# A change to a kernel

A Trainium2 kernel in raw Bass. Each change is traced through the code before it is run; then its result is given, and at the end why.

## The inputs

From the reference program:

~~~python
kernel_name = 'mk_adaln_d1_jaxref_r8_cde214'
_drawn_inputs = setup_inputs
def setup_inputs(seed: int=0):
    np.random.seed(seed)
    _w = jnp.asarray
    def _L0_attn_setup():
        import math
        import jax, jax.numpy as jnp
        import numpy as np
        N_HEADS = 16
        D_EMBED = 128
        key = jax.random.key(seed)
        ks = jax.random.split(key, 5)
        b, l, d = (2, 256, D_EMBED)
        return {'x': jax.random.normal(ks[0], (b, l, d), dtype=jnp.float32), 'w_in': jax.random.normal(ks[1], (3 * d, d), dtype=jnp.float32) * 0.02, 'b_in': jax.random.normal(ks[2], (3 * d,), dtype=jnp.float32) * 0.02, 'w_out': jax.random.normal(ks[3], (d, d), dtype=jnp.float32) * 0.02, 'b_out': jax.random.normal(ks[4], (d,), dtype=jnp.float32) * 0.02}
    _L0_attn_in = _L0_attn_setup()
    def _L0_ffn_setup():
        import jax, jax.numpy as jnp
        import numpy as np
        B, S, D, E, F = (2, 256, 128, 14, 256)
        key = jax.random.key(seed)
        k = jax.random.split(key, 4)
        h = jax.random.normal(k[0], (B, S, D), dtype=jnp.float32)
        router_w = jax.random.normal(k[1], (D, E), dtype=jnp.float32) * 0.02
        w1 = jax.random.uniform(k[2], (E, D, F), dtype=jnp.float32, minval=-1.0, maxval=1.0) * float(np.sqrt(6.0 / D))
        w2 = jax.random.uniform(k[3], (E, F, D), dtype=jnp.float32, minval=-1.0, maxval=1.0) * float(np.sqrt(6.0 / F))
        b1 = jnp.zeros((E, F), dtype=jnp.float32)
        b2 = jnp.zeros((E, D), dtype=jnp.float32)
        return {'h': h, 'router_w': router_w, 'w1': w1, 'b1': b1, 'w2': w2, 'b2': b2}
    _L0_ffn_in = _L0_ffn_setup()
    _L0_c = _w((lambda *s: np.random.randn(*s).astype(np.float32) * 0.05)(32, 128))
    _L0_wmod = _w((lambda *s: np.random.randn(*s).astype(np.float32) * 0.05)(128, 6 * 128) * 128 ** (-0.5))
    _d = {'L0_attn_x': _L0_attn_in['x'], 'L0_attn_w_in': _L0_attn_in['w_in'], 'L0_attn_b_in': _L0_attn_in['b_in'], 'L0_attn_w_out': _L0_attn_in['w_out'], 'L0_attn_b_out': _L0_attn_in['b_out'], 'L0_ffn_router_w': _L0_ffn_in['router_w'], 'L0_ffn_w1': _L0_ffn_in['w1'], 'L0_ffn_b1': _L0_ffn_in['b1'], 'L0_ffn_w2': _L0_ffn_in['w2'], 'L0_ffn_b2': _L0_ffn_in['b2'], 'L0_c': _L0_c, 'L0_wmod': _L0_wmod}
    _x0 = _d['L0_attn_x']
    _d['L0_attn_x'] = jax.random.normal(jax.random.fold_in(jax.random.key(seed), 1), (32, 256, 128), dtype=_x0.dtype)
    del _x0
    return _d
def setup_inputs(seed=0):
    import zlib
    import numpy as np
    out = dict(_drawn_inputs(seed))
    spreads = {'L0_ffn_b1': (0.0, 2.0), 'L0_ffn_b2': (0.0, 2.0)}
    factors = {'L0_attn_w_in': 4.175, 'L0_attn_b_in': 8.0, 'L0_attn_w_out': 4.152, 'L0_attn_b_out': 8.0}
    for name, (base, spread) in spreads.items():
        noise = np.random.default_rng([zlib.crc32(name.encode()), seed]).standard_normal(out[name].shape)
        drawn = base * np.exp(spread * noise) if base else spread * noise
        out[name] = jnp.asarray(drawn.astype(out[name].dtype))
    for name, factor in factors.items():
        out[name] = (out[name] * factor).astype(out[name].dtype)
    return out
~~~

## The kernel

This version passes the check below. Parts that the changes do not touch are left out, as marked.

~~~python
from contextlib import ExitStack
import concourse.bass as bass
from concourse import mybir
from concourse.alu_op_type import AluOpType as ALU
F32 = mybir.dt.float32
BF16 = mybir.dt.bfloat16
I32 = mybir.dt.int32
ACT = mybir.ActivationFunctionType
AX_X = mybir.AxisListType.X
ds = bass.ds
P = 128
D = 128
B = 32
L = 256
LT = L // P
T = B * LT
NTOK = B * L
H = 16
DH = D // H
E = 14
# ... lines 21 to 28 left out
Q_PART = [0, 1, 2, 0, 1, 0]
K_PART = [0, 0, 0, 1, 1, 2]
# ... lines 31 to 33 left out
PAD_AT = E * ROOM
H2, X2, GW, ID = 0, D, 2 * D, 3 * D
ROW = 3 * D + 1
NO_TOKEN = float(1 << 20)
SLOTS = 16
NT = T + E - 1
# ... lines 40 to 45 left out
MODROWS = 5
MOD_GA, MOD_BIAS, MOD_SCALE, MOD_SHIFT, MOD_GB = range(MODROWS)
def need(eng, sem, value):
    if isinstance(value, int) and value <= 0:
        return
    eng.wait_ge(sem, value)
class Steps:
    def __init__(self, eng, sem, held):
        self.eng, self.sem, self.held, self.n = eng, sem, held, 0
    def then(self, ins):
        self.after(self.did(ins))
    def did(self, ins):
        self.n += 1
        ins.then_inc(self.sem, 1)
        return self.n
    def after(self, n, plain=False):
# ... lines 62 to 66 left out
class Batch:
    def __init__(self, n):
        self.n = n
    def there(self):
        return 0 <= self.n < B
    def ago(self, j):
        return Batch(self.n - j)
    def slot(self, ring):
        return self.n % ring
    def earlier(self, ring):
# ... lines 77 to 84 stand in the diff
    drain()
def in_range(j):
# ... lines 87 to 90 left out
def build_adaln_attention_moe(nc, x, w_qkv, b_qk, b_v, w_out, b_out, router_w, w1x, w2, b2, c_t, wmod,
                              ident, before, expert_row, first_row, tile_numbers, token_numbers, out):
    with ExitStack() as ctx:
        def sb(name, shape, dt=F32):
            return ctx.enter_context(nc.sbuf_tensor(name, shape, dt))
        def ps(name, shape, dt=F32):
            return ctx.enter_context(nc.psum_tensor(name, shape, dt))
        def sem(name):
            return ctx.enter_context(nc.semaphore(name))
        def dram(name, shape, dt=F32):
# ... lines 101 to 103 left out
        table = dram("table", (PAD_AT + P, ROW))
        x_tiles = x.rearrange("b (t p) d -> p (b t) d", p=P)
        out_rows = out.rearrange("b l d -> (b l) d")
        ident_s = sb("ident_s", [P, P])
        before_s = sb("before_s", [P, P], BF16)
        before_f = sb("before_f", [P, P])
        ones_s = sb("ones_s", [P, P], BF16)
        w_qkv_s = sb("w_qkv_s", [P, 3, D])
        w_qk_s = sb("w_qk_s", [P, 2, D])
# ... lines 113 to 121 left out
        expert_s = sb("expert_s", [P, 3, E])
# ... lines 123 to 128 left out
        shift_a = sb("shift_a", [P, B])
        scale_a = sb("scale_a", [P, B])
        minus_half = sb("minus_half", [P, 2 * LT])
        eps_s = sb("eps_s", [P, 2 * LT])
        gelu_first = sb("gelu_first", [P, 2])
        batch_s = sb("batch_s", [P, LT], I32)
        pad_tile = sb("pad_tile", [P, ROW])
        x_s = sb("x_s", [P, T, D])
# ... lines 137 to 141 left out
        mv = sb("mv", [P, 2, LT, 2])
        rstd = sb("rstd", [P, 2, 2 * LT])
# ... lines 144 to 150 stand in the diff
        neg_max = sb("neg_max", [P, 2, LT * H])
        exp_sum = sb("exp_sum", [P, 2, LT * H])
        inverse = sb("inverse", [P, LT * H])
        att = sb("att", [P, LT, D])
        att_t = sb("att_t", [P, L])
        mod_b = [sb(f"mod_b{r}", [P, MODROWS, D]) for r in range(RING_MOD)]
        w_gated = sb("w_gated", [P, D])
# ... lines 158 to 173 stand in the diff
        count_i = sb("count_i", [P, 2, E], I32)
        tile_no = sb("tile_no", [NT, 2])
        x_room = x_s[:, :, :].rearrange("p t d -> p (t d)")
# ... lines 177 to 194 left out
        side_b = ps("side_b", [P, 512])
        xhat_p = side_a[:, 0:L]
        att_p = side_a[:, 0:L]
        v_p = side_a[:, L:2 * L]
# ... lines 199 to 206 stand in the diff
        map_out = [side_a[0:1, n * NT:n * NT + NT] for n in range(2)]
        turned = [scores[:, 2, m * 512:m * 512 + P] for m in range(2)]
# ... lines 209 to 242 left out
        rstd_ready = sem("rstd_ready")
        centred = sem("centred")
        xhat1_ready = sem("xhat1_ready")
# ... lines 246 to 248 left out
        qk_done = sem("qk_done")
# ... lines 250 to 260 left out
        v_done = sem("v_done")
# ... lines 262 to 266 left out
        xhat2_ready = sem("xhat2_ready")
        h2_ready = sem("h2_ready")
# ... lines 269 to 274 stand in the diff
        ranked = sem("ranked")
        counted = sem("counted")
# ... lines 277 to 283 stand in the diff
        rows_loaded = [sem(f"rows_loaded{s}") for s in range(SLOTS)]
        x_turned = sem("x_turned")
# ... lines 286 to 316 left out
        def load_stacks_by(eng, p, sides):
            for side in sides:
                to, part_of = ((q_stack, Q_PART), (k_stack, K_PART))[side]
# ... lines 320 to 323 left out
        def _(sp):
# ... lines 325 to 367 left out
            def pad_front(b):
                for e in PADS_AT.get(b.n, ()):
                    sp.dma_start(table[ROOM * e:ROOM * e + P, :], pad_tile[:, :]).then_inc(pad_stored, 16)
            def iteration(b):
                load_late(b)
                r = b.slot(RING_MOD)
                sp.dma_start(mod_b[r][:, :, :], mod_rows[ds(b.n, 1), :].broadcast_to([P, MODROWS * D])).then_inc(mod_b_loaded[r], 16)
                if b.ago(-2).there():
                    store_parts(b.ago(-2))
                    sp.wait_ge(scored, PAIRS * b.n + PAIRS)
                    load_stacks_by(sp, b.slot(2), (0, 1))
                pad_front(b)
# ... lines 380 to 387 stand in the diff
                need(sp, out_stored[s], 16 * turn)
                sp.dma_start(rows_in[s][:, :], table[ds(rows_of_turn[s], P), :]).then_inc(rows_loaded[s], 16)
            over_tiles(load, 0)
            for s in range(SLOTS):
                sp.wait_ge(out_stored[s], 16 * len(range(s, NT, SLOTS)))
        @block.gpsimd
        def _(pool):
            steps = Steps(pool, pool_steps, pool_held)
            pool.memset(ones_s[:, :], 1.0).then_inc(consts_set, 1)
            pool.memset(minus_half[:, :], -0.5).then_inc(consts_set, 1)
            pool.memset(eps_s[:, :], EPS).then_inc(consts_set, 1)
            pool.memset(one_hot[:, :, :], 0.0).then_inc(consts_set, 1)
            pool.memset(batch_s[:, :], L).then_inc(consts_set, 1)
            pool.memset(pad_tile[:, 0:ID], 0.0).then_inc(pad_set, 1)
            pool.memset(pad_tile[:, ID:ROW].bitcast(I32), int(NO_TOKEN)).then_inc(pad_set, 1)
# ... lines 403 to 405 left out
            def mod_row(b, r):
                return mod_b[b.slot(RING_MOD)][:, r:r + 1, :].broadcast_to([P, LT, D])
            def root(count):
                pool.wait_ge(stats, count)
# ... lines 410 to 422 stand in the diff
                def each_head(v):
                    return v.rearrange("p (n o) -> p n o", o=1).broadcast_to([P, LT * H, DH])
                pool.tensor_tensor(att[:, :, :].rearrange("p t (h d) -> p (t h) d", d=DH), each_head(exp_sum[:, b.slot(2), :]),
                                   each_head(inverse[:, :]), ALU.mult).then_inc(att_ready, 1)
            def gate(b):
                pool.wait_ge(mod_b_loaded[b.slot(RING_MOD)], 16 * b.earlier(RING_MOD) + 16)
                need(pool, projected, b.n)
                pool.tensor_tensor(w_gated[:, :], w_out_s[:, :], mod_b[b.slot(RING_MOD)][:, MOD_GA, :], ALU.mult).then_inc(gated, 1)
# ... lines 431 to 457 stand in the diff
            normalise_x(Batch(1))
            root(3)
# ... lines 460 to 462 left out
            def iteration(b):
                root(b.n + 4)
# ... lines 465 to 471 stand in the diff
                    split_by(pool, steps, b.ago(-2))
                if b.ago(1).there():
# ... lines 474 to 492 stand in the diff
                pool.indirect_dma_start(out_rows, bass.IndirectOffsetOnAxis(ap=rows_in[s][:, ID:ROW].bitcast(I32), axis=0),
                                        out_s[s][:, :], None, bounds_check=NTOK - 1, oob_is_err=False).then_inc(out_stored[s], 16)
            over_tiles(store, 0)
        @block.scalar
        def _(act):
            act.dma_start(wmod_s[:, 0:2 * D], wmod[:, 0:2 * D]).then_inc(wmod_loaded, 16)
            act.dma_start(ident_s[:, :], ident).then_inc(w_qk_loaded, 16)
            act.wait_ge(c_loaded, 16)
            act.activation(silu_s[:, 0, :], c_s[:, :], ACT.Exp, scale=-1.0).then_inc(exp_c, 1)
# ... lines 502 to 511 left out
                last.then_inc(exped, 1)
            def take_att(b):
# ... lines 514 to 537 stand in the diff
            act.dma_start(tile_no[:, :], tile_numbers).then_inc(w_in_loaded, 16)
            act.dma_start(token_id[:, :], token_numbers).then_inc(w_in_loaded, 16)
            act.dma_start(next_row[:, :], first_row.broadcast_to([P, E])).then_inc(w_in_loaded, 16)
            first = [parts[:, 0, side, :, :] for side in range(2)]
            act.wait_ge(b_taken, 1)
            act.wait_ge(first_q_done, 1)
            act.activation(first[0][:, 0, :], first_qk[0], ACT.Identity, bias=b_qk_s[:, 1, 0:1]).then_inc(first_high, 1)
            act.wait_ge(qk_done, 1)
            act.activation(first[1][:, 0, :], first_qk[1], ACT.Identity, bias=b_qk_s[:, 1, 1:2]).then_inc(first_high, 1)
            act.wait_ge(first_rest, 1)
            act.copy(first[0][:, 1, :], rest[:, 0, :]).then_inc(first_middle, 1)
# ... lines 549 to 571 left out
        def _(pe):
# ... lines 573 to 583 left out
            def turn_x(b):
                pe.wait_ge(xhat1_ready, b.done())
                need(pe, h_ready, b.n)
                need(pe, x2_ready, b.n - 3)
                for t in range(LT):
                    last = pe.transpose(xhat_p[:, t * P:t * P + P], xhat1[b.slot(2)][:, t, :], ident_s[:, :])
                last.then_inc(xhat1_turned, 1)
# ... lines 591 to 600 stand in the diff
                    pe.wait_ge(stacked[p], 16 * LOADS_STACK * b.earlier(2) + 16 * LOADS_STACK)
                need(pe, exped, PAIRS * b.n + i - RING + 1)
                t, g = i // 4, i % 4 * 2
                for j in range(2):
                    for e in range(2):
                        r = slice(64 * e, 64 * e + 64)
                        at = e * 512 + j * L
                        last = pe.matmul(scores[:, c, at:at + L], q_stack[p][r, g + j, t * P:t * P + P],
                                         k_stack[p][r, g + j, :], start=True, stop=True)
                last.then_inc(scored, 1)
            def turn_att(b):
                pe.wait_ge(att_ready, b.done())
                pe.wait_ge(h_ready, b.done(3))
                if not b.ago(-3).there():
                    need(pe, x2_ready, b.n)
                for t in range(LT):
                    last = pe.transpose(att_p[:, t * P:t * P + P], att[:, t, :], ident_s[:, :])
# ... lines 618 to 624 stand in the diff
                for t in range(LT):
                    last = pe.matmul(x2_p[:, t * P:t * P + P], opt_t[:, t * P:t * P + P], w_gated[:, :], start=True, stop=True)
                last.then_inc(projected, 1)
# ... lines 628 to 649 stand in the diff
            turn_x(Batch(0))
            pe.wait_ge(h_ready, 1)
            pe.matmul(first_qk[0], w_qk_s[:, 0, :], h_t[0][:, :], start=True, stop=True).then_inc(first_q_done, 1)
            pe.matmul(first_qk[1], w_qk_s[:, 1, :], h_t[0][:, :], start=True, stop=True).then_inc(qk_done, 1)
# ... lines 654 to 658 left out
            pe.wait_ge(mod_taken, 2)
# ... lines 660 to 673 stand in the diff
                score(b, 4)
                if b.ago(-2).there():
                    project_k(b.ago(-2))
                score(b, 5)
# ... lines 678 to 703 stand in the diff
                last = pe.matmul(map_out[n], map_f[:, 3 + n:4 + n], ident_s[0:NT, 0:NT], start=True, stop=True)
# ... lines 705 to 708 left out
            def tile(j, s, turn):
                if s == 0:
                    experts[:] = load_many(pe, expert_late, SLOTS * turn, SLOTS, 0, E - 1)
                if in_range(j):
                    pe.wait_ge(rows_loaded[s], 16 * turn + 16)
                    need(pe, x_t_ready, j - 1)
                    pe.transpose(turned[s % 2], rows_in[s][:, H2:H2 + D], ident_s[:, :]).then_inc(x_turned, 1)
# ... lines 716 to 734 left out
        def _(dve):
# ... lines 736 to 742 left out
            dve.tensor_tensor(silu_s[:, 2, :], c_s[:, :], silu_s[:, 1, :], ALU.mult).then_inc(silu_done, 1)
            step = {}
            def sums_of_rows(src, bn, key):
                for t in range(LT):
                    last = dve.bn_stats(bn[:, t, :], src(t))
                step[key] = steps.did(last)
# ... lines 749 to 755 stand in the diff
                        dve.wait_ge(x_loaded[n], 16)
                sums_of_rows(lambda t: x_row(b, t), bn1, "x")
            def stats_x2(b):
                dve.wait_ge(x2_ready, b.done())
                steps.plain()
                sums_of_rows(lambda t: x2_row(b, t), bn2, "rows")
            def means(of_x, of_rows, taken=0):
# ... lines 763 to 767 left out
                if of_rows:
                    steps.after(step["rows"], plain=True)
# ... lines 770 to 782 stand in the diff
                    step["scaled"] = steps.did(dve.scalar_tensor_tensor(
                        out=h_scaled[:, t, :], in0=x2_row(b, t), scalar=mv[:, 1, t, 0:1], in1=mod_b[b.slot(RING_MOD)][:, MOD_SCALE, :],
                        op0=ALU.subtract, op1=ALU.mult))
                dve.wait_ge(rstd_ready, count)
# ... lines 787 to 798 stand in the diff
                need(dve, parts_ready, b.n)
                dve.tensor_tensor(qk[:, :, :], side_b[:, :].rearrange("p (s t) -> p s t", s=2),
                                  b_qk_s[:, 1, :].rearrange("p (s o) -> p s o", o=1).broadcast_to([P, 2, L]), ALU.add).then_inc(qk_ready, 1)
            def row_max(b, i):
                dve.wait_ge(scored, PAIRS * b.n + i + 1)
                t, g = i // 4, i % 4 * 2
                to = neg_max[:, b.slot(2), t * H:t * H + H].rearrange("p (e g) -> p e g", e=2)[:, :, g:g + 2]
                dve.tensor_reduce(to, scores[:, (PAIRS * b.n + i) % RING, :].rearrange("p (e j m) -> p e j m", e=2, j=2),
                                  AX_X, ALU.max, negate=True).then_inc(maxed, 1)
            def invert_sums(b):
                dve.wait_ge(exped, PAIRS * b.n + PAIRS)
                need(dve, att_ready, b.n)
                dve.reciprocal(inverse[:, :], exp_sum[:, b.slot(2), :]).then_inc(inverted, 1)
            def weigh_values(b):
                dve.wait_ge(v_done, b.done())
                dve.scalar_tensor_tensor(out=opt_t[:, :], in0=v_p, scalar=b_v_s[:, 0:1], in1=att_t[:, :],
                                         op0=ALU.add, op1=ALU.mult).then_inc(opt_t_ready, 1)
            def take_h2(b):
                dve.wait_ge(h2_turned, b.done())
                need(dve, logits_done, b.n)
                dve.tensor_copy(h2_t[:, :], h2_turn).then_inc(h2_t_ready, 1)
# ... lines 820 to 868 stand in the diff
            dve.tensor_copy(ident_qk[:, :].rearrange("p (e d g) -> p e d g", e=2, d=DH),
                            ident_s[:, :].rearrange("p (e g d) -> p e d g", e=2, g=HALF)).then_inc(weights_scaled, 1)
            for n in range(2):
                dve.tensor_scalar(w_qk_s[:, n, :].rearrange("p (e d g) -> p e d g", e=2, d=DH),
                                  w_qkv_s[:, n, :].rearrange("p (e g d) -> p e d g", e=2, g=HALF),
                                  (SCALE, 1.0)[n], None, ALU.mult).then_inc(weights_scaled, 1)
# ... lines 875 to 877 left out
            dve.wait_ge(rstd_ready, 1)
# ... lines 879 to 926 left out
            dve.wait_ge(xhat1_ready, 3)
# ... lines 928 to 930 left out
            def prepare_map():
                e_row = expert_s[0:NT, 1, :]
                of_e = e_row.rearrange("p (e o) -> p e o", o=1).broadcast_to([NT, E, E])
                than_e = e_row.rearrange("p (o e) -> p o e", o=1).broadcast_to([NT, E, E])
                dve.tensor_tensor(below_it[:, :, :], of_e, than_e, ALU.is_gt)
                dve.memset(sums_of[:, 0, :], 1.0)
                steps.then(dve.tensor_copy(sums_of[:, 1, :], e_row))
                for v in (expert_now, expert_late, tile_row):
# ... lines 939 to 1040 stand in the diff
            steps.then(dve.tensor_copy(count_f[:, 0, :], count_i[:, 1, :]))
            tiles = count_f[0:NT, 0, :].rearrange("p (o e) -> p o e", o=1).broadcast_to([NT, E, E])
# ... lines 1043 to 1125 left out
~~~

## The check

Each version is built for the chip and then run in the instruction-level simulator with its race detector on. The run must end, and the outputs must be finite and agree with the reference within bounds. A version can fail by a data race, a semaphore race, a deadlock, NaN or inf, wrong values, a read of memory that it has not written, or a refusal by the build. The simulator fills memory that was never written with NaN and refuses most reads of bytes that still belong to an earlier tile.

## Change 1, to the kernel above

~~~diff
--- before.py
+++ after.py
@@ -77,8 +77,25 @@
         return self.n // ring
     def done(self, ahead=0):
         return min(self.n + 1 + ahead, B)
-RING_MOD = 6
+class Group:
+    def __init__(self, n):
+        self.n = n
+        self.batches = (2 * n, 2 * n + 1) if n < PAIRED else (PAIRED + n,)
+        self.tiles = slice(2 * LT - LT * len(self.batches), 2 * LT)
+    def at(self, b):
+        first = self.tiles.start + LT * self.batches.index(b)
+        return slice(first, first + LT)
+def group_of(b):
+    return Group(b // 2 if b < 2 * PAIRED else b - PAIRED)
+PAIRED = B // 2 - 1
+RING_MOD = 8
+RING_ROWS = 6
+RING_H = 6
 PADS_AT = {0: range(0, 5), 1: range(5, 10), 2: range(10, E + 1)}
+def marking(b):
+    return Group(b.n // 2 - 2) if b.n % 2 == 0 and b.n >= 4 else None
+def placing(b):
+    return Group(b.n // 2 - 2) if b.n % 2 == 1 and b.n >= 5 else None
 def over_batches(iteration, drain):
     for k in range(B):
         iteration(Batch(k))
@@ -144,7 +161,7 @@
         xhat1 = [sb(f"xhat1_{p}", [P, LT, D]) for p in range(2)]
         centred1 = sb("centred1", [P, LT, D])
         xhat2 = sb("xhat2", [P, LT, D])
-        h_t = [sb(f"h_t{r}", [P, L]) for r in range(RING_MOD)]
+        h_t = [sb(f"h_t{r}", [P, L]) for r in range(RING_H)]
         qk = sb("qk", [P, 2, L])
         rest = sb("rest", [P, 2, L])
         parts = sb("parts", [P, 2, 2, 3, L], BF16)
@@ -158,16 +175,17 @@
         opt_t = sb("opt_t", [P, L])
         h_scaled = sb("h_scaled", [P, LT, D])
         h2_t = sb("h2_t", [P, L])
-        rows = [sb(f"rows{r}", [P, LT, ROW]) for r in range(3)]
-        top = sb("top", [P, LT])
-        below = sb("below", [P, LT, E])
-        exp_l = sb("exp_l", [P, LT, E])
-        first = sb("first", [P, LT, E])
-        rank_top = sb("rank_top", [P, LT])
-        one_hot = sb("one_hot", [P, LT + 1, E], BF16)
-        weight = sb("weight", [P, 2, LT])
-        place = sb("place", [P, 2, LT, E])
-        place_i = [sb(f"place_i{r}", [P, LT], I32) for r in range(3)]
+        rows = [sb(f"rows{r}", [P, LT, ROW]) for r in range(RING_ROWS)]
+        logit_s = sb("logit_s", [P, 2 * LT, E])
+        top = sb("top", [P, 2 * LT])
+        below = sb("below", [P, 2 * LT, E])
+        exp_l = sb("exp_l", [P, 2 * LT, E])
+        first = sb("first", [P, 2 * LT, E])
+        rank_top = sb("rank_top", [P, 2 * LT])
+        one_hot = sb("one_hot", [P, 2 * LT + 1, E], BF16)
+        weight = sb("weight", [P, 2, 2 * LT])
+        place = sb("place", [P, 2, 2 * LT, E])
+        place_i = [sb(f"place_i{r}", [P, 2 * LT], I32) for r in range(3)]
         next_row = sb("next_row", [P, E])
         token_id = sb("token_id", [P, LT], I32)
         count_f = sb("count_f", [P, 8, E])
@@ -199,8 +217,7 @@
         x2_p = side_a[:, 0:L]
         h2_turn = side_b[:, 0:L]
         logit_p = side_b[:, L:L + LT * E]
-        rank_p = side_b[:, L + 32:L + 32 + (LT + 1) * E]
-        total_p = side_b[:, L + 32 + LT * E:L + 32 + (LT + 1) * E]
+        rank_p = side_b[:, L + 32:L + 32 + (2 * LT + 1) * E].rearrange("p (t e) -> p t e", e=E)
         first_qk = [scores[:, 2, 512:512 + L], scores[:, 1, 0:L]]
         hidden = [scores[:, 0, m * 512:m * 512 + F] for m in range(2)]
         expert_out = [scores[:, 1, m * 512:m * 512 + D] for m in range(2)]
@@ -269,6 +286,7 @@
         h2_turned = sem("h2_turned")
         h2_t_ready = sem("h2_t_ready")
         logits_done = sem("logits_done")
+        logits_taken = sem("logits_taken")
         below_ready = sem("below_ready")
         expl_ready = sem("expl_ready")
         hot_ready = sem("hot_ready")
@@ -277,7 +295,7 @@
         placed = sem("placed")
         weighed = sem("weighed")
         weighted = sem("weighted")
-        scattered = [sem(f"scattered{r}") for r in range(3)]
+        scattered = [sem(f"scattered{r}") for r in range(RING_ROWS)]
         map_set = sem("map_set")
         map_turned = sem("map_turned")
         map_ready = sem("map_ready")
@@ -380,8 +398,8 @@
             over_batches(iteration, lambda: None)
             sp.wait_ge(map_ready, 1)
             rows_of_turn = list(load_many(sp, tile_row, 0, SLOTS, 0, PAD_AT))
-            for r in range(3):
-                sp.wait_ge(scattered[r], 16 * LT * len(range(r, B, 3)))
+            for r in range(RING_ROWS):
+                sp.wait_ge(scattered[r], 16 * LT * len(range(r, B, RING_ROWS)))
             def load(j, s, turn):
                 if s == 0 and j > 0:
                     rows_of_turn[:] = load_many(sp, tile_row, SLOTS * turn, SLOTS, 0, PAD_AT)
@@ -410,13 +428,14 @@
                 var = mv[:, :, :, 1:2].rearrange("p k t o -> p (k t o)")
                 steps.then(pool.tensor_tensor(rstd[:, 0, :], var, eps_s[:, :], ALU.add))
                 pool.tensor_tensor(rstd[:, 1, :], rstd[:, 0, :], minus_half[:, :], ALU.pow).then_inc(rstd_ready, 1)
+            def normalise(of, to, rows_of, done):
+                for t in range(LT):
+                    last = pool.tensor_scalar(to[:, t, :], rows_of(t), mv[:, of, t, 0:1], rstd[:, 1, of * LT + t:of * LT + t + 1],
+                                              ALU.subtract, ALU.mult)
+                last.then_inc(done, 1)
             def normalise_x(b):
-                x_b = x_s[:, ds(LT * b.n, LT), :]
-                pool.tensor_tensor(centred1[:, :, :], x_b, mv[:, 0, :, 0:1].broadcast_to([P, LT, D]), ALU.subtract).then_inc(centred, 1)
                 pool.wait_ge(rstd_ready, b.n + 1)
-                pool.wait_ge(centred, b.done())
-                root_of = rstd[:, 1, 0:LT].rearrange("p (t o) -> p t o", o=1).broadcast_to([P, LT, D])
-                pool.tensor_tensor(xhat1[b.slot(2)][:, :, :], centred1[:, :, :], root_of, ALU.mult).then_inc(xhat1_ready, 1)
+                normalise(0, xhat1[b.slot(2)], lambda t: x_s[:, LT * b.n + t, :], xhat1_ready)
             def attention_rows(b):
                 pool.wait_ge(inverted, b.done())
                 need(pool, att_turned, b.n)
@@ -431,27 +450,30 @@
             def add_bias(b):
                 x_b = x_s[:, ds(LT * b.n, LT), :]
                 pool.tensor_tensor(x_b, x_b, mod_row(b, MOD_BIAS), ALU.add).then_inc(biased, 1)
-            def modulate2(b):
+            def modulate2(b, count):
+                pool.wait_ge(rstd_ready, count)
+                normalise(1, xhat2, lambda t: rows[b.slot(RING_ROWS)][:, t, X2:X2 + D], xhat2_ready)
                 pool.wait_ge(xhat2_ready, b.done())
                 steps.then(pool.tensor_tensor(h_scaled[:, :, :], xhat2[:, :, :], mod_row(b, MOD_SCALE), ALU.mult))
-                pool.tensor_tensor(rows[b.slot(3)][:, :, H2:H2 + D], h_scaled[:, :, :], mod_row(b, MOD_SHIFT),
+                pool.tensor_tensor(rows[b.slot(RING_ROWS)][:, :, H2:H2 + D], h_scaled[:, :, :], mod_row(b, MOD_SHIFT),
                                    ALU.add).then_inc(h2_ready, 1)
             def scatter(b):
-                pool.wait_ge(weighed, b.done())
-                r = b.slot(3)
+                g = group_of(b.n)
+                pool.wait_ge(weighed, g.n + 1)
+                r, at = b.slot(RING_ROWS), g.at(b.n)
                 pool.tensor_tensor(rows[r][:, :, ID:ROW].bitcast(I32), token_id[:, :].rearrange("p (t o) -> p t o", o=1),
                                    batch_s[:, :].rearrange("p (t o) -> p t o", o=1), ALU.add)
                 steps.then(pool.tensor_tensor(token_id[:, :], token_id[:, :], batch_s[:, :], ALU.add))
                 pool.tensor_tensor(rows[r][:, :, GW:GW + D], mod_row(b, MOD_GB),
-                                   weight[:, 1, :].rearrange("p (t o) -> p t o", o=1).broadcast_to([P, LT, D]),
+                                   weight[:, 1, at].rearrange("p (t o) -> p t o", o=1).broadcast_to([P, LT, D]),
                                    ALU.mult).then_inc(weighted, 1)
                 if b.n == 0:
                     pool.wait_ge(pad_stored, 16 * (E + 1))
-                pool.wait_ge(placed, b.done())
+                pool.wait_ge(placed, g.n + 1)
                 pool.wait_ge(weighted, b.done())
                 steps.plain()
                 for t in range(LT):
-                    pool.indirect_dma_start(table, bass.IndirectOffsetOnAxis(ap=place_i[r][:, t:t + 1], axis=0),
+                    pool.indirect_dma_start(table, bass.IndirectOffsetOnAxis(ap=place_i[g.n % 3][:, at.start + t:at.start + t + 1], axis=0),
                                             rows[r][:, t, :], None).then_inc(scattered[r], 16)
             root(1)
             root(2)
@@ -465,7 +487,7 @@
                 if b.ago(1).there():
                     attention_rows(b.ago(1))
                 if b.ago(2).there():
-                    modulate2(b.ago(2))
+                    modulate2(b.ago(2), b.n + 4)
                 if b.ago(1).there():
                     gate(b.ago(1))
                 if b.ago(-2).there():
@@ -474,19 +496,19 @@
                     add_bias(b.ago(1))
                 if b.ago(-3).there():
                     normalise_x(b.ago(-3))
-                if b.ago(3).there():
-                    scatter(b.ago(3))
+                if b.ago(5).there():
+                    scatter(b.ago(5))
             def drain():
                 last = Batch(B - 1)
                 root(B + 4)
                 attention_rows(last)
-                modulate2(last.ago(1))
+                modulate2(last.ago(1), B + 4)
                 gate(last)
                 add_bias(last)
-                scatter(last.ago(2))
+                scatter(last.ago(4))
                 root(B + 5)
-                scatter(last.ago(1))
-                scatter(last)
+                for n in (3, 2, 1, 0):
+                    scatter(last.ago(n))
             over_batches(iteration, drain)
             def store(j, s, turn):
                 pool.wait_ge(out_ready, j + 1)
@@ -514,24 +536,24 @@
                 act.wait_ge(att_turned, b.done())
                 need(act, opt_t_ready, b.n)
                 act.copy(att_t[:, :], att_p).then_inc(att_t_ready, 1)
-            def router_exp(b):
-                act.wait_ge(below_ready, b.done())
-                act.activation(exp_l[:, :, :], below[:, :, :], ACT.Exp).then_inc(expl_ready, 1)
+            def router_exp(g):
+                act.wait_ge(below_ready, g.n + 1)
+                act.activation(exp_l[:, g.tiles, :], below[:, g.tiles, :], ACT.Exp).then_inc(expl_ready, 1)
             def iteration(b):
                 for i in range(PAIRS):
                     exp_pair(b, i)
-                    if i == 0 and b.ago(3).there():
-                        router_exp(b.ago(3))
-                    if i == 4 and b.ago(1).there():
+                    if i == 0 and placing(b):
+                        router_exp(placing(b))
+                    if i == 3 and b.ago(1).there():
                         take_att(b.ago(1))
             def drain():
                 last = Batch(B - 1)
-                router_exp(last.ago(2))
+                router_exp(Group(PAIRED - 1))
                 take_att(last)
-                router_exp(last.ago(1))
-                router_exp(last)
-                act.wait_ge(expl_ready, B)
-                act.activation(gelu_first[:, :], exp_l[:, 0, 0:2], ACT.Gelu)
+                router_exp(Group(PAIRED))
+                router_exp(Group(PAIRED + 1))
+                act.wait_ge(expl_ready, PAIRED + 2)
+                act.activation(gelu_first[:, :], exp_l[:, 2 * LT - 1, 0:2], ACT.Gelu)
             act.dma_start(b_v_s[:, :], b_v.rearrange("o d -> d o")).then_inc(w_in_loaded, 16)
             act.dma_start(before_f[:, :], before).then_inc(w_in_loaded, 16)
             act.dma_start(expert_s[:, :, :], expert_row.broadcast_to([P, 3 * E])).then_inc(w_in_loaded, 16)
@@ -591,10 +613,11 @@
             def project_q(b):
                 pe.wait_ge(h_ready, b.done())
                 need(pe, qk_ready, b.n)
-                need(pe, counted, b.n - 4)
-                pe.matmul(side_b[:, 0:L], w_qk_s[:, 0, :], h_t[b.slot(RING_MOD)][:, :], start=True, stop=True)
+                need(pe, logits_taken, b.n - 4)
+                need(pe, counted, (b.n - 2) // 2 - 1)
+                pe.matmul(side_b[:, 0:L], w_qk_s[:, 0, :], h_t[b.slot(RING_H)][:, :], start=True, stop=True)
             def project_k(b):
-                pe.matmul(side_b[:, L:2 * L], w_qk_s[:, 1, :], h_t[b.slot(RING_MOD)][:, :], start=True, stop=True).then_inc(qk_done, 1)
+                pe.matmul(side_b[:, L:2 * L], w_qk_s[:, 1, :], h_t[b.slot(RING_H)][:, :], start=True, stop=True).then_inc(qk_done, 1)
             def score(b, i):
                 p, c = b.slot(2), (PAIRS * b.n + i) % RING
                 if i == 0:
@@ -618,7 +641,7 @@
                 last.then_inc(att_turned, 1)
             def project_v(b):
                 pe.wait_ge(att_t_ready, b.done())
-                pe.matmul(v_p, w_qkv_s[:, 2, :], h_t[b.slot(RING_MOD)][:, :], start=True, stop=True).then_inc(v_done, 1)
+                pe.matmul(v_p, w_qkv_s[:, 2, :], h_t[b.slot(RING_H)][:, :], start=True, stop=True).then_inc(v_done, 1)
             def project_out(b):
                 pe.wait_ge(opt_t_ready, b.done())
                 pe.wait_ge(gated, b.done())
@@ -628,22 +651,28 @@
             def turn_h2(b):
                 pe.wait_ge(h2_ready, b.done())
                 pe.wait_ge(qk_ready, b.done(4))
-                if not b.ago(-4).there():
-                    need(pe, counted, b.n)
                 for t in range(LT):
-                    last = pe.transpose(h2_turn[:, t * P:t * P + P], rows[b.slot(3)][:, t, H2:H2 + D], ident_s[:, :])
+                    last = pe.transpose(h2_turn[:, t * P:t * P + P], rows[b.slot(RING_ROWS)][:, t, H2:H2 + D], ident_s[:, :])
                 last.then_inc(h2_turned, 1)
             def route(b):
                 pe.wait_ge(h2_t_ready, b.done())
+                need(pe, logits_taken, b.n)
                 for t in range(LT):
                     last = pe.matmul(logit_p[:, t * E:t * E + E], h2_t[:, t * P:t * P + P], router_s[:, :], start=True, stop=True)
                 last.then_inc(logits_done, 1)
-            def rank(b):
-                pe.wait_ge(hot_ready, b.done())
-                hot = one_hot[:, :, :].rearrange("p t e -> p (t e)")
-                pe.matmul(rank_p, before_s[:, :], hot, start=True, stop=False, skip_group_check=True)
-                pe.matmul(rank_p[:, E:3 * E], ones_s[:, :], hot[:, 0:2 * E], start=False, stop=False, skip_group_check=True)
-                pe.matmul(total_p, ones_s[:, :], hot[:, 0:E], start=False, stop=True, skip_group_check=True).then_inc(ranked, 1)
+            def rank(g, taken):
+                pe.wait_ge(hot_ready, g.n + 1)
+                pe.wait_ge(logits_taken, taken)
+                need(pe, counted, g.n)
+                def blocks(v, low, high):
+                    return v[:, low:high, :].rearrange("p t e -> p (t e)")
+                low, total = g.tiles.start, 2 * LT
+                pe.matmul(blocks(rank_p, low, total + 1), before_s[:, :], blocks(one_hot, low, total + 1),
+                          start=True, stop=False, skip_group_check=True)
+                for k in range(1, total - low + 1):
+                    last = pe.matmul(blocks(rank_p, low + k, total + 1), ones_s[:, :], blocks(one_hot, low, total + 1 - k),
+                                     start=False, stop=(k == total - low), skip_group_check=True)
+                last.then_inc(ranked, 1)
             pe.wait_ge(weights_scaled, 3)
             pe.wait_ge(b_qk_loaded, 16)
             pe.matmul(scores[:, 2, 0:2], ident_qk[:, :], b_qk_s[:, 0, :], start=True, stop=True).then_inc(b_qk_turned, 1)
@@ -660,14 +689,16 @@
             pe.wait_ge(w_in_loaded, 16 * LOADS_IN)
             def iteration(b):
                 score(b, 0)
+                if b.ago(3).there():
+                    route(b.ago(3))
                 if b.ago(2).there():
                     project_out(b.ago(2))
+                if placing(b):
+                    rank(placing(b), b.n - 2)
                 score(b, 1)
-                if b.ago(3).there():
-                    rank(b.ago(3))
-                score(b, 2)
                 if b.ago(-2).there():
                     turn_x(b.ago(-2))
+                score(b, 2)
                 score(b, 3)
                 if b.ago(-2).there():
                     project_q(b.ago(-2))
@@ -678,26 +709,27 @@
                 if b.ago(1).there():
                     turn_att(b.ago(1))
                 score(b, 6)
-                if b.ago(2).there():
-                    turn_h2(b.ago(2))
                 if b.ago(1).there():
                     project_v(b.ago(1))
                 score(b, 7)
                 if b.ago(2).there():
-                    route(b.ago(2))
+                    turn_h2(b.ago(2))
             def drain():
                 last = Batch(B - 1)
+                route(last.ago(2))
                 project_out(last.ago(1))
-                rank(last.ago(2))
+                rank(Group(PAIRED - 1), B - 2)
                 turn_att(last)
+                pe.wait_ge(counted, PAIRED)
                 turn_h2(last.ago(1))
                 project_v(last)
                 route(last.ago(1))
                 project_out(last)
-                rank(last.ago(1))
+                rank(Group(PAIRED), B - 1)
+                pe.wait_ge(counted, PAIRED + 1)
                 turn_h2(last)
                 route(last)
-                rank(last)
+                rank(Group(PAIRED + 1), B)
             over_batches(iteration, drain)
             pe.wait_ge(map_set, 1)
             for n in range(2):
@@ -749,7 +781,7 @@
             def x_row(b, t):
                 return x_s[:, ds(LT * b.n + t, 1), :].rearrange("p t d -> p (t d)")
             def x2_row(b, t):
-                return rows[b.slot(3)][:, t, X2:X2 + D]
+                return rows[b.slot(RING_ROWS)][:, t, X2:X2 + D]
             def stats_x(b):
                 for n, chunk in enumerate(X_CHUNKS):
                     if b.n == chunk[0]:
@@ -770,13 +802,6 @@
                     for t in range(LT):
                         last = dve.bn_aggr(mv[:, 1, t, :], bn2[:, t, :])
                 last.then_inc(stats, 1)
-            def normalise_x2(b, count):
-                dve.wait_ge(rstd_ready, count)
-                need(dve, h2_ready, b.n)
-                for t in range(LT):
-                    last = dve.tensor_scalar(xhat2[:, t, :], x2_row(b, t), mv[:, 1, t, 0:1], rstd[:, 1, LT + t:LT + t + 1],
-                                             ALU.subtract, ALU.mult)
-                last.then_inc(xhat2_ready, 1)
             def own_h2(b, count):
                 dve.wait_ge(h2_ready, b.n)
                 for t in range(LT):
@@ -787,12 +812,12 @@
                 steps.after(step["scaled"])
                 for t in range(LT):
                     last = dve.scalar_tensor_tensor(
-                        out=rows[b.slot(3)][:, t, H2:H2 + D], in0=h_scaled[:, t, :], scalar=rstd[:, 1, LT + t:LT + t + 1],
+                        out=rows[b.slot(RING_ROWS)][:, t, H2:H2 + D], in0=h_scaled[:, t, :], scalar=rstd[:, 1, LT + t:LT + t + 1],
                         in1=mod_b[b.slot(RING_MOD)][:, MOD_SHIFT, :], op0=ALU.mult, op1=ALU.add)
                 last.then_inc(h2_ready, 1)
             def make_h(b):
                 dve.wait_ge(xhat1_turned, b.done())
-                dve.tensor_scalar(h_t[b.slot(RING_MOD)][:, :], xhat_p, scale_a[:, ds(b.n, 1)], shift_a[:, ds(b.n, 1)],
+                dve.tensor_scalar(h_t[b.slot(RING_H)][:, :], xhat_p, scale_a[:, ds(b.n, 1)], shift_a[:, ds(b.n, 1)],
                                   ALU.mult, ALU.add).then_inc(h_ready, 1)
             def take_qk(b):
                 dve.wait_ge(qk_done, b.done())
@@ -820,49 +845,56 @@
             def residual(b):
                 dve.wait_ge(projected, b.done())
                 dve.wait_ge(biased, b.done())
-                r = b.slot(3)
-                need(dve, scattered[r], 16 * LT * b.earlier(3))
+                r = b.slot(RING_ROWS)
+                need(dve, scattered[r], 16 * LT * b.earlier(RING_ROWS))
                 dve.tensor_tensor(rows[r][:, :, X2:X2 + D], x2_p.rearrange("p (t d) -> p t d", t=LT),
                                   x_s[:, ds(LT * b.n, LT), :], ALU.add).then_inc(x2_ready, 1)
             def bcast(v):
-                return v.rearrange("p (t o) -> p t o", o=1).broadcast_to([P, LT, E])
-            def per_tile(v):
-                return v.rearrange("p (o e) -> p o e", o=1).broadcast_to([P, LT, E])
+                return v.rearrange("p (t o) -> p t o", o=1).broadcast_to([P, v.shape[1], E])
+            def per_tile(g, v):
+                return v.rearrange("p (o e) -> p o e", o=1).broadcast_to([P, LT * len(g.batches), E])
             logits = logit_p.rearrange("p (t e) -> p t e", t=LT)
-            def highest(b):
+            def take_logits(b):
                 dve.wait_ge(logits_done, b.done())
-                step["top"] = steps.did(dve.tensor_reduce(top[:, :], logits, AX_X, ALU.max))
-            def compare(b):
+                dve.tensor_copy(logit_s[:, group_of(b.n).at(b.n), :], logits).then_inc(logits_taken, 1)
+            def highest(g):
+                dve.wait_ge(logits_taken, g.batches[-1] + 1)
+                step["top"] = steps.did(dve.tensor_reduce(top[:, g.tiles], logit_s[:, g.tiles, :], AX_X, ALU.max))
+            def compare(g):
                 steps.after(step["top"])
-                dve.tensor_tensor(below[:, :, :], logits, bcast(top[:, :]), ALU.subtract).then_inc(below_ready, 1)
-            def candidates(b):
-                dve.wait_ge(below_ready, b.done())
-                step["first"] = steps.did(dve.scalar_tensor_tensor(out=first[:, :, :], in0=below[:, :, :], scalar=0.0,
-                                                    in1=per_tile(expert_s[:, 0, :]), op0=ALU.is_ge, op1=ALU.mult))
-            def choose(b):
+                need(dve, expl_ready, g.n)
+                dve.tensor_tensor(below[:, g.tiles, :], logit_s[:, g.tiles, :], bcast(top[:, g.tiles]),
+                                  ALU.subtract).then_inc(below_ready, 1)
+            def candidates(g):
+                dve.wait_ge(below_ready, g.n + 1)
+                step["first"] = steps.did(dve.scalar_tensor_tensor(out=first[:, g.tiles, :], in0=below[:, g.tiles, :], scalar=0.0,
+                                                    in1=per_tile(g, expert_s[:, 0, :]), op0=ALU.is_ge, op1=ALU.mult))
+            def choose(g):
                 steps.after(step["first"])
-                step["rank"] = steps.did(dve.tensor_reduce(rank_top[:, :], first[:, :, :], AX_X, ALU.max))
-            def mark(b):
+                step["rank"] = steps.did(dve.tensor_reduce(rank_top[:, g.tiles], first[:, g.tiles, :], AX_X, ALU.max))
+            def mark(g):
                 steps.after(step["rank"])
-                dve.tensor_tensor(one_hot[:, 0:LT, :], first[:, :, :], bcast(rank_top[:, :]), ALU.is_equal).then_inc(hot_ready, 1)
-            def find_place(b):
-                dve.wait_ge(ranked, b.done())
-                step["place"] = steps.did(dve.tensor_tensor(place[:, 0], rank_p[:, 0:LT * E].rearrange("p (t e) -> p t e", t=LT),
-                                                            per_tile(next_row[:, :]), ALU.add))
-            def own_place(b):
+                need(dve, ranked, g.n)
+                dve.tensor_tensor(one_hot[:, g.tiles, :], first[:, g.tiles, :], bcast(rank_top[:, g.tiles]), ALU.is_equal).then_inc(hot_ready, 1)
+            def find_place(g):
+                dve.wait_ge(ranked, g.n + 1)
+                step["place"] = steps.did(dve.tensor_tensor(place[:, 0, g.tiles, :], rank_p[:, g.tiles, :],
+                                                            per_tile(g, next_row[:, :]), ALU.add))
+            def count_rows(g):
                 steps.after(step["place"])
-                dve.tensor_tensor(next_row[:, :], next_row[:, :], total_p, ALU.add).then_inc(counted, 1)
-                step["own"] = steps.did(dve.tensor_tensor(place[:, 1], place[:, 0], one_hot[:, 0:LT, :], ALU.mult))
-            def note_place(b):
+                dve.tensor_tensor(next_row[:, :], next_row[:, :], rank_p[:, 2 * LT, :], ALU.add).then_inc(counted, 1)
+            def own_place(g):
+                step["own"] = steps.did(dve.tensor_tensor(place[:, 1, g.tiles, :], place[:, 0, g.tiles, :], one_hot[:, g.tiles, :], ALU.mult))
+            def note_place(g):
                 steps.after(step["own"])
-                dve.tensor_reduce(place_i[b.slot(3)][:, :], place[:, 1], AX_X, ALU.max).then_inc(placed, 1)
-            def weigh(b):
-                dve.wait_ge(expl_ready, b.done())
-                step["weight"] = steps.did(dve.tensor_reduce(weight[:, 0, :], exp_l[:, :, :], AX_X, ALU.add))
-            def invert_weight(b):
+                dve.tensor_reduce(place_i[g.n % 3][:, g.tiles], place[:, 1, g.tiles, :], AX_X, ALU.max).then_inc(placed, 1)
+            def weigh(g):
+                dve.wait_ge(expl_ready, g.n + 1)
+                step["weight"] = steps.did(dve.tensor_reduce(weight[:, 0, g.tiles], exp_l[:, g.tiles, :], AX_X, ALU.add))
+            def invert_weight(g):
                 steps.after(step["weight"])
-                need(dve, weighted, b.n)
-                dve.reciprocal(weight[:, 1, :], weight[:, 0, :]).then_inc(weighed, 1)
+                need(dve, weighted, g.batches[0])
+                dve.reciprocal(weight[:, 1, g.tiles], weight[:, 0, g.tiles]).then_inc(weighed, 1)
             stats_x(Batch(0))
             means(True, False)
             dve.wait_ge(w_qk_loaded, 16 * LOADS_QK)
@@ -939,102 +971,111 @@
                     steps.then(dve.memset(v[:, :], 0))
             def iteration(b):
                 ahead, fresh = b.ago(-2), b.ago(-3)
-                tail, norm, routed = b.ago(1), b.ago(2), b.ago(3)
-                if routed.there():
-                    highest(routed)
+                tail, norm, logit = b.ago(1), b.ago(2), b.ago(3)
+                marked, placed_now = marking(b), placing(b)
                 if fresh.there():
                     stats_x(fresh)
-                if routed.there():
-                    compare(routed)
+                if logit.there():
+                    take_logits(logit)
                 row_max(b, 0)
-                if routed.there():
-                    candidates(routed)
-                    choose(routed)
-                    mark(routed)
-                row_max(b, 1)
                 if norm.there():
                     residual(norm)
                     stats_x2(norm)
+                row_max(b, 1)
+                if ahead.there():
+                    make_h(ahead)
+                if placed_now:
+                    find_place(placed_now)
+                    count_rows(placed_now)
+                if marked:
+                    highest(marked)
                 row_max(b, 2)
+                if b.n == 3:
+                    prepare_map()
                 if fresh.there() or norm.there():
                     means(fresh.there(), norm.there(), b.n + 3)
-                if ahead.there():
-                    make_h(ahead)
-                if b.n == 3:
-                    prepare_map()
-                if routed.there():
-                    find_place(routed)
-                    own_place(routed)
-                    note_place(routed)
+                if marked:
+                    compare(marked)
+                    candidates(marked)
+                if placed_now:
+                    own_place(placed_now)
                 row_max(b, 3)
-                if norm.there():
-                    normalise_x2(norm, b.n + 4)
                 if tail.there():
                     invert_sums(tail)
-                if routed.there():
-                    weigh(routed)
-                    invert_weight(routed)
+                if placed_now:
+                    note_place(placed_now)
+                    weigh(placed_now)
+                if marked:
+                    choose(marked)
                 row_max(b, 4)
                 if ahead.there():
                     take_qk(ahead)
                 row_max(b, 5)
+                if tail.there():
+                    weigh_values(tail)
+                if placed_now:
+                    invert_weight(placed_now)
+                if marked:
+                    mark(marked)
                 row_max(b, 6)
                 if norm.there():
                     take_h2(norm)
-                if tail.there():
-                    weigh_values(tail)
                 row_max(b, 7)
             def drain():
-                last = Batch(B - 1)
-                routed = last.ago(2)
-                highest(routed)
-                compare(routed)
-                candidates(routed)
-                choose(routed)
-                mark(routed)
-                norm = last.ago(1)
+                last, norm = Batch(B - 1), Batch(B - 2)
+                pair, one, other = Group(PAIRED - 1), Group(PAIRED), Group(PAIRED + 1)
+                take_logits(last.ago(2))
                 residual(norm)
                 stats_x2(norm)
                 means(False, True)
-                find_place(routed)
-                own_place(routed)
-                note_place(routed)
+                highest(pair)
+                compare(pair)
+                candidates(pair)
+                choose(pair)
+                mark(pair)
+                find_place(pair)
+                count_rows(pair)
+                own_place(pair)
+                note_place(pair)
                 invert_sums(last)
-                normalise_x2(norm, B + 4)
-                weigh(routed)
-                invert_weight(routed)
+                weigh(pair)
+                invert_weight(pair)
                 take_h2(norm)
                 weigh_values(last)
-                highest(norm)
-                compare(norm)
-                candidates(norm)
-                choose(norm)
-                mark(norm)
+                take_logits(norm)
+                highest(one)
+                compare(one)
+                candidates(one)
+                choose(one)
+                mark(one)
                 residual(last)
                 stats_x2(last)
                 means(False, True)
-                find_place(norm)
-                own_place(norm)
-                note_place(norm)
+                find_place(one)
+                count_rows(one)
+                own_place(one)
+                note_place(one)
                 dve.wait_ge(stats, B + 5)
                 steps.plain()
                 own_h2(last, B + 5)
-                weigh(norm)
-                invert_weight(norm)
+                weigh(one)
+                invert_weight(one)
                 take_h2(last)
-                highest(last)
-                compare(last)
-                candidates(last)
-                choose(last)
-                mark(last)
-                weigh(last)
-                invert_weight(last)
-                find_place(last)
-                own_place(last)
-                note_place(last)
+                take_logits(last)
+                highest(other)
+                compare(other)
+                candidates(other)
+                choose(other)
+                mark(other)
+                weigh(other)
+                invert_weight(other)
+                find_place(other)
+                count_rows(other)
+                own_place(other)
+                note_place(other)
             over_batches(iteration, drain)
             first_e = expert_s[:, 2, :]
-            dve.wait_ge(counted, B)
+            dve.wait_ge(counted, PAIRED + 2)
             steps.then(dve.scalar_tensor_tensor(out=count_i[:, 0, :], in0=next_row[:, :], scalar=float(P - 1 - P), in1=first_e,
                                                 op0=ALU.add, op1=ALU.subtract))
             steps.then(dve.tensor_scalar(count_i[:, 1, :], count_i[:, 0, :], P.bit_length() - 1, None, ALU.arith_shift_right))
~~~

### Trace

1. The hunks, in order.
- `Group`, `group_of`, `PAIRED = 15`, `RING_MOD` 6→8, `RING_ROWS = RING_H = 6`, `marking`, `placing`.
- `h_t` ring 6 under a new name; `rows` 3→6; router buffers widened to 2·LT = 4 tiles; new `logit_s`.
- `rank_p` becomes side_b columns 288..357 (5 blocks of 14).
- New semaphore `logits_taken`; `scattered` has 6.
- Pool: `normalise` by tensor_scalar, `modulate2(b, count)`, `scatter` by group at delay 5.
- ScalarE: `router_exp` per group, `take_att` at i == 3.
- PE: `project_q`, `turn_h2`, `route`, `rank` waits and positions.
- DVE: `normalise_x2` removed, router per group, new iteration and drain.

2. Group numbers. `group_of(b)`: b<30 gives b//2, 30→15, 31→16. Group(15).batches = (30,), Group(16) = (31,). Tiles are 0..4 for pairs and 2..4 for singles. `at(30)` is slice(2,4). Group count is 17 = PAIRED+2. `marking`: b=4→0, ..., 30→13. `placing`: b=5→0, ..., 31→13. Group 14 (batches 28, 29) is left for the drain: `Group(PAIRED - 1)`. Every group occurs once.

3. Space. `rows`: three more × 2×385×4 = 9240 bytes; `mod_b`: two × 5×128×4 = 5120; router extras: below one KiB or so. About 15 KiB per partition is added. `x_s` is 64×128×4 = 32768 bytes. The full total cannot be formed because many allocations are left out.

4. Does `rank_p` collide within side_b? 256+32+70 = 358 ≤ 512. `logit_p` is 256..283. Start column for a single is 288+28 = 316. First matmul has start=True over blocks low..4, and clears the bank's written bits; later ones cover low+k..4 and add. Total block 4: before_s times one_hot[4] (zero by memset) plus ones times block 4-k for k=1..4-low, i.e. blocks low..3. Block t gets ones times earlier blocks. For k = total-low the range is block `total` only, and `one_hot[low:low+1]`. Correct sums. Old `one_hot` data in blocks 0,1 is not read by singles. `one_hot` block 4 is set only by the memset of the whole buffer. One rank per group of at most 256 tokens; bf16 holds 0/1 exactly.

5. side_b sharing. Users: project_q/k (0..511), h2_turn 0..255, logits 256..283, rank. PE order for iteration b: route(b-3), rank(placing), project_q(b+2), project_k(b+2), turn_h2(b-2). DVE order: take_logits(b-3), take_qk, take_h2, with find_place/count_rows after row_max 1.
For b=5: route(2) needs h2_t_ready 3 (take_h2(2) in DVE iteration 4) and logits_taken 2. Logits of b-3 occupy the same bank as h2_turn, already read by take_h2. rank(g, b-2): logits_taken b-2 = take_logits(b-3) done. So rank's write comes after the logits are read. project_q(b+2=7): `logits_taken` ≥ 3, i.e. batch 2; `counted` ≥ (7-2)//2-1 = 1: group 0 counted. At b=4: project_q(6): logits_taken 2, counted 1? (6-2)//2-1 = 1. That requires group 0 counted at iteration 4, but rank(0) is issued on PE only in iteration 5.

6. Correct or refute this: Batch(6) at iteration 4, since `b.ago(-2)` is b.n+2. (6-2)//2 - 1 = 4//2 - 1 = 2-1 = 1. `need(pe, counted, 1)`: value > 0, hence a real wait on counted ≥ 1. Who increments? `count_rows` only, in DVE: group 0 when `placing(b)` is true, b odd and ≥5. Group 0 at b=5: `b.n // 2 - 2` = 5//2-2 = 0. So first increment is in DVE iteration 5, after `dve.wait_ge(ranked, g.n+1)`, and `ranked` comes from PE `rank(placing(b), ...)` in iteration 5. PE would wait in iteration 4.7. Does another line raise `counted`? In the printed code `counted` is raised only by `count_rows`: `.then_inc(counted, 1)`. The totals agree: `dve.wait_ge(counted, PAIRED + 2)` expects 17, one per group, so no hidden extra increment fits. Is the argument really b+2? `ago(j)` returns `Batch(self.n - j)`, so `project_q(b.ago(-2))` at iteration 4 is Batch(6). `need` skips only values ≤ 0, so 1 is a real wait. Is `if placing(b):` true at 4? `b.n % 2 == 1` fails, giving None. So PE reaches `need(pe, counted, ...)` of iteration 4 having issued no `rank` at all.

8. Can DVE or another engine release it? DVE in iteration 4 does `marking(4)` = Group(0), and `row_max(4, 4)` waits for `scored` ≥ 8·4+5 = 37. `score(4, 4)` follows `project_q` in PE's program, so `scored` stops at 36. DVE therefore stops at `row_max(4, 4)`, before iteration 5's `find_place(Group(0))`; that would also wait for `ranked` ≥ 1, which PE has not issued. A true cycle: PE waits on counted, counted on ranked, ranked on PE's later instruction.

9. Neighbouring trips, to confirm the formula. Iteration k requires k//2-1: k=2→0, k=3→0, k=4→1, k=5→1, k=6→2. Groups counted by that point: k=5→1, k=6→1, k=7→2. Odd trips match; even trips from 4 on ask for one too many. The removed `need(pe, counted, b.n - 4)` asked 2 at k=4, when rank of batches 0 and 1 had been issued, so the per-batch form was satisfiable. The companion `logits_taken` wait of 2 at k=4 is satisfiable: DVE's `take_logits(Batch(1))` precedes `row_max(4, 0)`.

10. Does anything fail before iteration 4? `normalise_x(b+3)` overwrites xhat1 slot (b+1)%2; it is behind `root(b.n + 4)`, whose stats follow `make_h(b+2)` on DVE, so turn_x(b+1) is done. `modulate2(b-2, b+4)` reads X2 and `mv` after the same stats count; xhat2 is closed by `xhat2_ready`. `turn_h2(b-2)` waits `qk_ready` b+3, which take_qk(b+2) supplies in the same iteration before take_h2. `route(0)` at iteration 3 has its h2_t from iteration 2, and `take_logits(0)` precedes `row_max(3, 0)`. `logit_s` rows are written by `take_logits` of both batches before `highest` waits for `logits_taken` = 2 at group 0. `scatter` starts only at b=5, so rows slots 0..2 are not yet reused. `take_att` at i == 3 needs `att_turned` of batch b-1, issued by PE after score(b, 5). Score(b, 5) waits `exped` ≥ 8b+5-RING+1. With `RING` left out but scores printed with c up to 2, taking 3 gives exped ≥ 8b+3, meaning pairs 0..2. ScalarE runs `exp_pair(b, 3)` before the take, so this closes.

11. Drain, briefly. rank(14) is followed by `wait_ge(counted, PAIRED)` = 15, and DVE counts group 14 beforehand; this is consistent, but not reached.

12. Weighing. The even-trip wait `need(pe, counted, (b.n - 2) // 2 - 1)` in `project_q` stops PE at Batch(6), independent of timing, with every other engine then blocked behind `scored`. No earlier certain fault was found in the printed lines; the SBUF total and the left-out lines remain unseen. The forecast is a hang.

Verdict before the run: it deadlocks (chance of passing: 4 in 100).

### Result

The version deadlocked.

~~~text
DeadlockException: Deadlock detected!
simulate(): machine quiescent with 30 timeline(s) still parked — deadlock:
  core 0 I-1482: parked on SemWait { wait: SyncWait { sync_type: semaphore, id: 163, ant_name: Some("qk_ready"), wait_mode: sem_ge_imm, wait_value: Some(7), wait_reg: None }, receive_overhead_ns: 8 }
  core 0 I-186: parked on SemWait { wait: SyncWait { sync_type: semaphore, id: 164, ant_name: Some("parts_ready"), wait_mode: sem_ge_imm, wait_value: Some(7), wait_reg: None }, receive_overhead_ns: 0 }
  core 0 I-3329: parked on SemWait { wait: SyncWait { sync_type: semaphore, id: 173, ant_name: Some("att_turned"), wait_mode: sem_ge_imm, wait_value: Some(4), wait_reg: None }, receive_overhead_ns: 4 }
  core 0 I-5382: parked on SemWait { wait: SyncWait { sync_type: semaphore, id: 191, ant_name: Some("counted"), wait_mode: sem_ge_imm, wait_value: Some(1), wait_reg: None }, receive_overhead_ns: 29 }
[cut]
~~~

## Trying a fix

Steps 6 and 8: `counted` at 1, in the cut message, is `project_q` of Batch(6); `qk_ready` 7 and `att_turned` 4 lie behind it. A repair must count only groups ranked by then. Separately, `note_place(other)` reuses group 13's `place_i[1]` without awaiting batch 27's scatter.

~~~diff
--- before.py
+++ after.py
@@ -615,5 +615,5 @@
                 need(pe, qk_ready, b.n)
                 need(pe, logits_taken, b.n - 4)
-                need(pe, counted, (b.n - 2) // 2 - 1)
+                need(pe, counted, (b.n - 5) // 2)
                 pe.matmul(side_b[:, 0:L], w_qk_s[:, 0, :], h_t[b.slot(RING_H)][:, :], start=True, stop=True)
             def project_k(b):
@@ -1073,4 +1073,6 @@
                 count_rows(other)
                 own_place(other)
+                reused = last.ago(4)
+                dve.wait_ge(scattered[reused.slot(RING_ROWS)], 16 * LT * reused.earlier(RING_ROWS) + 16 * LT)
                 note_place(other)
             over_batches(iteration, drain)
~~~

Iterations 4 to 7 now ask for 0, 1, 1 and 2 counted groups, exactly those ranked, and iteration 29 asks for 13. The added wait is for 160 on `scattered[3]`, its final count; batch 27 scatters early in the Pool drain without needing the last group, so no cycle forms. The main risk is a race in a reordered part or a left-out line that the early stop hid. Chance of passing: 80 in 100.

The patched version passed the check.

The run confirms that both hunks together pass; it was not run on a chip. `(b.n - 5) // 2` cures the cycle and gives nothing up. No run tested the wait on `scattered[3]` alone, so a fault at `place_i[1]` is not proven. It holds the last `note_place` behind batch 27's scatter, giving up that overlap. No further printed place needs mending: `residual` already orders the earlier reuses of `place_i`.

## Why change 1 failed

A wait that a later instruction of the same engine must satisfy, directly or through another engine, never ends. The kernel's own order of `project_q` and `rank` decides it: a projection may ask for only as many groups as PE has issued ranks for. Before the change `b.n - 4` kept to this, because `rank` then ran once per batch. The new count still keeps the next projection from overwriting unread ranks in `side_b`.

A chip would hang too: the Trainium skill's page on debugging hangs names unsatisfiable semaphore waits as a cause.

The trace in hindsight. Step 6 decided it, by evaluating the new wait for batch 6 and finding no earlier `rank`; steps 8 and 9 closed the cycle and gave the parity.

Step 4 is false in "One rank per group of at most 256 tokens": a paired group has 4 tiles of 128, so 512 tokens. The sums it checked are unaffected.

Step 8's stop of DVE at `scored` 37 is consistent with the message, but that line is not among those printed. Step 12 is false in "every other engine then blocked behind `scored`": `take_att(3)` waits for PE's own `turn_att(3)`, not for `scored`. Step 3's space doubt is settled, since the patched version, whose allocations are the same, passed. Step 10 rests `RING` = 3 on left-out lines. Step 11 checks the drain's `counted` waits but not the reuse of `place_i[1]` by group 16, which the patched version orders after batch 27's scatter.

To carry over. When a per-batch step becomes a per-group step, tabulate for odd and even trips the count that each wait asks against the increments that can come without any later instruction of the waiting engine.
